# A change to a kernel

A Trainium2 kernel in Tile for eight cores. Each change is traced through the code before it is run; then its result is given, and at the end why.

## The inputs

From the reference program:

~~~python
kernel_name = 'mk_adaln_d1_jaxref_r8_30023c'
~~~

The reference program's inputs, by name, type and shape, before any split over the cores:

~~~text
L0_attn_inputs: bfloat16 [2, 1024, 512]
L0_attn_conv_w: bfloat16 [3, 512, 384]
L0_attn_conv_b: bfloat16 [384]
L0_attn_wq: bfloat16 [128, 16, 64]
L0_attn_bq: bfloat16 [16, 64]
L0_attn_wk: bfloat16 [128, 16, 64]
L0_attn_bk: bfloat16 [16, 64]
L0_attn_wv: bfloat16 [128, 16, 64]
L0_attn_bv: bfloat16 [16, 64]
L0_attn_wo: bfloat16 [16, 64, 128]
L0_attn_bo: bfloat16 [128]
L0_attn_proj_w: bfloat16 [128, 512]
L0_attn_proj_b: bfloat16 [512]
L0_ffn_base_w: bfloat16 [512, 512]
L0_ffn_base_b: bfloat16 [512]
L0_ffn_A: bfloat16 [64, 512]
L0_ffn_B: bfloat16 [16, 512, 64]
L0_ffn_router_w: bfloat16 [16, 512]
L0_c: bfloat16 [2, 512]
L0_wmod: bfloat16 [512, 3072]
~~~

## The kernel

This version passes the check below.

~~~python
import numpy as np
import concourse.bass as bass
from concourse import mybir
BF = mybir.dt.bfloat16
F32 = mybir.dt.float32
OP = mybir.AluOpType
AF = mybir.ActivationFunctionType
AX = mybir.AxisListType
NEG = -1e30
EPS = 1e-5
ALL = ("core_a", "core_b", "hbm")
def input_shard_spec():
    return {
        "L0_wmod": (None, ALL),
        "L0_ffn_B": (ALL, None, None),
        "L0_ffn_base_w": (ALL, None),
    }
def kernel(tc, ins, outs):
    nc = tc.nc
    ins = {k: v[:] for k, v in ins.items()}
    out = outs[0][:].flatten_outer_dims()
    x_d = ins["L0_attn_inputs"].flatten_outer_dims()
    with (
        tc.sbuf_pool(name="w", bufs=1) as wp,
        tc.sbuf_pool(name="a", bufs=2) as ap_,
        tc.psum_pool(name="ps", bufs=1) as pp,
    ):
        def W(name, shape, dt=BF):
            return wp.tile(shape, dt, name=name)
        def PS(tag, shape, dt=F32):
            return pp.tile(shape, dt, name=tag, tag=tag)
        def T(name, shape, dt=BF):
            return ap_.tile(shape, dt, name=name)
        everym = W("everym", [128, 8, 6], F32)
        everw = W("everw", [128, 8, 768])
        every = W("every", [128, 2, 8, 512])
        with tc.collective(
            replica_groups=[list(range(8))], shared_outs=[everym[:], everw[:], every[:]], sems=8
        ) as cc:
            with tc.manual_schedule(engines={mybir.EngineType.PE, mybir.EngineType.SP}):
                build(tc, nc, ins, out, x_d, W, PS, T, everym, everw, every, cc)
def build(tc, nc, ins, out, x_d, W, PS, T, everym, everw, every, cc):
    g = nc.gpsimd
    pe = nc.tensor
    ve = nc.vector
    ac = nc.scalar
    ac.preload_act_table_set("natural_log_exp_and_others")
    c_sb = W("c_sb", [128, 2, 4])
    ac.dma_start(out=c_sb[:], in_=ins["L0_c"].rearrange("b (p k) -> p b k", p=128))
    wm = W("wm", [128, 4, 384])
    wm_d = ins["L0_wmod"].rearrange("(p k) n -> p k n", p=128)
    ac.dma_start(out=wm[:, 0:2], in_=wm_d[:, 0:2])
    batch = ve.partition_id() // 4
    pid = nc.sync.partition_id()
    x_sb = W("x_sb", [128, 2, 512])
    for b in range(2):
        nc.sync.dma_start(out=x_sb[:, b], in_=x_d[bass.ds(pid * 256 + b * 128, 128), :])
    nc.sync.dma_start(out=wm[:, 2:4], in_=wm_d[:, 2:4])
    cw = W("cw", [128, 3, 4, 384])
    cw_d = ins["L0_attn_conv_w"].rearrange("t (k p) n -> p t k n", p=128)
    nc.sync.dma_start(out=cw[:, 1], in_=cw_d[:, 1])
    xh = W("xh", [2, 512])
    nc.sync.dma_start(out=xh[0:1, :], in_=x_d[bass.ds((pid * 256 + 2047) % 2048, 1), :])
    nc.sync.dma_start(out=xh[1:2, :], in_=x_d[bass.ds((pid * 256 + 256) % 2048, 1), :])
    tab = np.ones((8, 2), np.float32)
    tab[[0, 4], 0] = 0.0
    tab[[3, 7], 1] = 0.0
    tab_d = nc.inline_tensor(tab, name="halo_mask")
    hm = W("hm", [128, 2], F32)
    nc.sync.dma_start(out=hm[:], in_=tab_d[bass.ds(pid, 1), :].broadcast_to([128, 2]))
    late_loads = []
    def late(**kw):
        late_loads.append(nc.sync.dma_start(**kw))
    late(out=cw[:, 0], in_=cw_d[:, 0])
    Bm = W("Bm", [128, 4, 2, 64])
    B_d = ins["L0_ffn_B"].rearrange("e (c p) r -> e p c r", p=128)
    for e in range(2):
        late(out=Bm[:, :, e], in_=B_d[e])
    bw = W("bw", [64, 512])
    late(out=bw[:], in_=ins["L0_ffn_base_w"])
    late(out=cw[:, 2], in_=cw_d[:, 2])
    rows = W("rows", [36, 128])
    g.dma_start(out=rows[0:3, :], in_=ins["L0_attn_conv_b"].flatten().rearrange("(c p) -> c p", p=128))
    g.dma_start(out=rows[3:11, :], in_=ins["L0_attn_bq"].rearrange("(c h) e -> c (h e)", h=2))
    g.dma_start(out=rows[11:19, :], in_=ins["L0_attn_bk"].rearrange("(c h) e -> c (h e)", h=2))
    g.dma_start(out=rows[19:27, :], in_=ins["L0_attn_bv"].rearrange("(c h) e -> c (h e)", h=2))
    g.dma_start(out=rows[27:28, :], in_=ins["L0_attn_bo"].flatten().rearrange("(c p) -> c p", p=128))
    g.dma_start(out=rows[28:32, :], in_=ins["L0_ffn_base_b"].flatten().rearrange("(c p) -> c p", p=128))
    g.dma_start(out=rows[32:36, :], in_=ins["L0_attn_proj_b"].flatten().rearrange("(c p) -> c p", p=128))
    a2 = W("a2", [128, 512])
    late(out=a2[0:64, :], in_=ins["L0_ffn_A"])
    late(out=a2[64:128, :], in_=ins["L0_ffn_A"])
    rw = W("rw", [16, 512])
    late(out=rw[:], in_=ins["L0_ffn_router_w"])
    wq = W("wq", [128, 1024])
    wk = W("wk", [128, 1024])
    wv = W("wv", [128, 1024])
    late(out=wq[:], in_=ins["L0_attn_wq"].rearrange("d h e -> d (h e)"))
    late(out=wk[:], in_=ins["L0_attn_wk"].rearrange("d h e -> d (h e)"))
    late(out=wv[:], in_=ins["L0_attn_wv"].rearrange("d h e -> d (h e)"))
    pw = W("pw", [128, 512])
    nc.sync.dma_start(out=pw[:], in_=ins["L0_attn_proj_w"])
    wo = W("wo", [128, 8, 128])
    nc.sync.dma_start(out=wo[:], in_=ins["L0_attn_wo"].rearrange("h e w -> (h e) w").rearrange("(c p) w -> p c w", p=128))
    zero = W("zero", [128, 512])
    ve.memset(zero[:], 0.0)
    def diag(name, val, base=0.0, op=OP.not_equal):
        t = W(name, [128, 128])
        ve.memset(t[:], base)
        g.affine_select(out=t[:], in_=t[:], pattern=[[-1, 128]], compare_op=op, fill=val, base=0, channel_multiplier=1)
        return t
    ident = diag("ident", 1.0)
    nident = diag("nident", -1.0)
    mq = diag("mq", NEG, op=OP.is_ge)
    mk = W("mk", [128, 128])
    ve.memset(mk[:], 0.0)
    g.affine_select(out=mk[:], in_=mk[:], pattern=[[1, 128]], compare_op=OP.is_ge, fill=NEG, base=0, channel_multiplier=-1)
    vaug = W("vaug", [128, 2, 16, 65])
    ve.memset(vaug[:, :, :, 64:65], 1.0)
    epst = W("epst", [128, 1], F32)
    ve.memset(epst[:], EPS)
    def warm(n, cols):
        ps = PS("o", [128, 512])
        for _ in range(n):
            pe.matmul(ps[:, 0:cols], zero[:, 0:128], zero[:, 0:cols], start=True, stop=True)
    warm(9, 512)
    region = tc.manual_schedule(engines={mybir.EngineType.DVE})
    region.__enter__()
    sg = W("sg", [128, 2, 4], F32)
    ac.activation(out=sg[:], in_=c_sb[:], func=AF.Exp, scale=-1.0)
    ve.tensor_scalar(out=sg[:], in0=sg[:], scalar1=1.0, scalar2=None, op0=OP.add)
    ve.reciprocal(out=sg[:], in_=sg[:])
    sc = W("sc", [128, 2, 4])
    ve.tensor_tensor(out=sc[:], in0=sg[:], in1=c_sb[:], op=OP.mult)
    ps = PS("m0", [128, 3, 2])
    for j in range(3):
        for k in range(4):
            pe.matmul(ps[:, j, :], wm[:, k, j * 128:(j + 1) * 128], sc[:, :, k], start=(k == 0), stop=(k == 3))
    mps = ps
    def send_mod():
        msg = W("msg", [128, 6], F32)
        ve.tensor_copy(out=msg[:], in_=mps[:].rearrange("p j b -> p (j b)"))
        inc = cc.remote_dma_broadcast_einops(everym[:], msg[:], remote_sem=cc.sems[0], repeat="R p f -> S p R f")
        cc.wait_inc(cc.sems[0], inc, acquire=[everym[:]])
    def rstd(rs, var, n):
        ac.activation(out=rs, in_=var, func=AF.Ln, bias=epst[0:n])
        ac.activation(out=rs, in_=rs, func=AF.Exp, scale=-0.5)
    def normed(dst, src, mean, rs):
        ve.tensor_scalar(out=dst, in0=src, scalar1=mean, scalar2=rs, op0=OP.subtract, op1=OP.mult)
    warm(4, 256)
    xn = W("xn", [128, 2, 512])
    mvs = []
    for b in range(2):
        st = T("st", [128, 6], F32)
        mv = T("mv", [128, 2], F32)
        rs = T("rs", [128, 1], F32)
        bn = ve.bn_stats(out=st[:], in_=x_sb[:, b, :])
        if b == 1:
            send_mod()
            tc.add_manual_dep(
                late_loads[0].ins, bn.ins.name,
                mybir.DependencyInfo(mybir.DependencyClass.Sync, mybir.DependencyReason.SCHED_ONLY),
                reason="keeps the DMA queues free for the modulation exchange")
        ve.bn_aggr(out=mv[:], in_=st[:])
        rstd(rs[:], mv[:, 1:2], 128)
        mvs.append((mv, rs))
    xT = [PS("s%d" % kk, [128, 2, 256], BF) for kk in range(2)]
    for b in range(2):
        normed(xn[:, b, :], x_sb[:, b, :], mvs[b][0][:, 0:1], mvs[b][1][:])
        for k in range(4):
            pe.transpose(xT[k // 2][:, k % 2, b * 128:(b + 1) * 128], xn[:, b, k * 128:(k + 1) * 128], ident[:])
        if b == 0:
            warm(2, 256)
    th = W("th", [128, 4, 2], F32)
    ev = everym[:].rearrange("p r (j b) -> p (r j) b", b=2)
    modc = W("modc", [128, 6, 4], F32)
    ve.tensor_copy(out=modc[:].rearrange("p v k -> p (v k)"), in_=ev[:, :, bass.ds(batch, 1)].rearrange("p g o -> p (g o)"))
    ve.tensor_scalar(out=modc[:, 1:5:3, :], in0=modc[:, 1:5:3, :], scalar1=1.0, scalar2=None, op0=OP.add)
    hT = W("hT", [128, 4, 258])
    for k in (0, 2, 1, 3):
        dst = hT[:, k, 1:257]
        src = xT[k // 2][:, k % 2, :]
        if k < 2:
            ve.tensor_scalar(out=dst, in0=src, scalar1=modc[:, 1, k:k + 1], scalar2=modc[:, 0, k:k + 1], op0=OP.mult, op1=OP.add)
        else:
            ac.activation(out=dst, in_=src, func=AF.Identity, scale=modc[:, 1, k:k + 1], bias=modc[:, 0, k:k + 1])
    xnh = W("xnh", [2, 512])
    sth = W("sth", [2, 6], F32)
    mvh = W("mvh", [2, 2], F32)
    rsh = W("rsh", [2, 1], F32)
    ve.bn_stats(out=sth[:], in_=xh[:])
    ve.bn_aggr(out=mvh[:], in_=sth[:])
    rstd(rsh[:], mvh[:, 1:2], 2)
    normed(xnh[:], xh[:], mvh[:, 0:1], rsh[:])
    region.__exit__(None, None, None)
    qkv = W("qkv", [128, 3, 256])
    cps = [PS(t, [128, 256]) for t in ("m0", "m1", "o")]
    warm_done = [0]
    def conv(t, gs):
        for gq in gs:
            for k in (0, 2, 1, 3):
                pe.matmul(cps[gq][:], cw[:, t, k, gq * 128:(gq + 1) * 128], hT[:, k, t:t + 256], start=(t == 1 and k == 0), stop=(t == 2 and k == 3))
    def ffn_weights():
        wmsg = W("wmsg", [128, 768])
        tw = PS("t0", [128, 768], BF)
        for c in range(4):
            pe.transpose(tw[:, c * 128:(c + 1) * 128], Bm[:, c].rearrange("p e r -> p (e r)"), ident[:])
        for k in range(4):
            pe.transpose(tw[:, 512 + k * 64:576 + k * 64], bw[:, k * 128:(k + 1) * 128], ident[0:64, 0:64])
        ac.mul(wmsg[:, 0:512], tw[:, 0:512], 0.5)
        ac.copy(out=wmsg[:, 512:768], in_=tw[:, 512:768])
        inc = cc.remote_dma_broadcast_einops(everw[:], wmsg[:], remote_sem=cc.sems[1], repeat="R p f -> S p R f")
        cc.wait_inc(cc.sems[1], inc, acquire=[everw[:]])
    gcol = W("gcol", [128, 4, 4])
    pwg = W("pwg", [128, 512])
    gbb = W("gbb", [128, 512], F32)
    gbias = W("gbias", [128, 512], F32)
    bo2 = W("bo2", [128, 1], F32)
    AT = W("AT", [128, 4, 128])
    RT = W("RT", [128, 4, 16])
    def gate_cols():
        gates = modc[:, 2:6:3, :]
        gs = W("gs", [128, 2, 4], F32)
        ga_ = W("ga_", [128, 2, 4], F32)
        gf = W("gf", [128, 2, 4], F32)
        ve.tensor_scalar(out=gs[:], in0=gates, scalar1=0.0, scalar2=2.0, op0=OP.is_ge, op1=OP.mult)
        ve.scalar_tensor_tensor(out=ga_[:], in0=gs[:], scalar=-1.0, in1=gates, op0=OP.add, op1=OP.mult)
        ve.tensor_scalar(out=ga_[:], in0=ga_[:], scalar1=0.25, scalar2=None, op0=OP.max)
        ve.scalar_tensor_tensor(out=gf[:], in0=gs[:], scalar=-1.0, in1=ga_[:], op0=OP.add, op1=OP.mult)
        ve.tensor_copy(out=gcol[:, 0:2], in_=gf[:])
        ve.tensor_tensor(out=gcol[:, 2], in0=gf[:, 1], in1=cols[:, 28:32], op=OP.mult)
        ve.tensor_tensor(out=gcol[:, 3], in0=gf[:, 0], in1=cols[:, 32:36], op=OP.mult)
    def gate_rows(i, tag="m1"):
        ps = PS(tag, [128, 512])
        for k in range(4):
            pe.matmul(ps[:, k * 128:(k + 1) * 128], gcol[:, i, k:k + 1].broadcast_to([128, 128]), ident[:], start=True, stop=True)
        return ps
    def prep_proj():
        ps = gate_rows(0, "t0")
        gab = W("gab", [128, 512])
        ac.copy(out=gab[:], in_=ps[:])
        g.tensor_tensor(out=pwg[:], in0=pw[:], in1=gab[:], op=OP.mult)
    def prep_gb():
        ps = gate_rows(1, "s0")
        ac.copy(out=gbb[:], in_=ps[:])
        ps = gate_rows(2, "s1")
        ve.tensor_copy(out=gbias[:], in_=ps[:])
    def prep_bo():
        ps = PS("m1", [128, 1])
        for c in range(8):
            pe.matmul(ps[:], wo[:, c, :], colb[:, 19 + c:20 + c], start=(c == 0), stop=(c == 7))
        ve.tensor_tensor(out=bo2[:], in0=ps[:], in1=cols[:, 27:28], op=OP.add)
    def prep_router():
        tp = PS("t1", [128, 4, 144], BF)
        for k in range(4):
            pe.transpose(tp[:, k, 0:128], a2[:, k * 128:(k + 1) * 128], ident[:])
        for k in range(4):
            pe.transpose(tp[:, k, 128:144], rw[:, k * 128:(k + 1) * 128], ident[0:16, 0:16])
        ac.copy(out=AT[:], in_=tp[:, :, 0:128])
        ac.copy(out=RT[:], in_=tp[:, :, 128:144])
    conv(1, (0, 1))
    tph = PS("t0", [128, 4, 2], BF)
    for k in range(4):
        pe.transpose(tph[:, k, :], xnh[:, k * 128:(k + 1) * 128], ident[0:2, 0:2])
    tpb = PS("t1", [128, 36], BF)
    pe.transpose(tpb[:], rows[:], ident[0:36, 0:36])
    conv(1, (2,))
    ve.tensor_tensor(out=th[:], in0=tph[:], in1=modc[:, 1].unsqueeze(2).broadcast_to([128, 4, 2]), op=OP.mult)
    ve.tensor_tensor(out=th[:], in0=th[:], in1=modc[:, 0].unsqueeze(2).broadcast_to([128, 4, 2]), op=OP.add)
    ve.tensor_tensor(out=hT[:, :, 0:258:257], in0=th[:], in1=hm[:, 0:2].unsqueeze(1).broadcast_to([128, 4, 2]), op=OP.mult)
    cols = W("cols", [128, 36], F32)
    ve.tensor_copy(out=cols[:], in_=tpb[:])
    colb = W("colb", [128, 36])
    ve.tensor_copy(out=colb[:], in_=cols[:])
    conv(0, range(3))
    ffn_weights()
    gate_cols()
    prep_gb()
    prep_proj()
    conv(2, range(3))
    ac.activation(out=qkv[:, 0, :], in_=cps[0][:], func=AF.Identity, bias=cols[:, 0:1])
    ve.tensor_scalar(out=qkv[:, 1, :], in0=cps[1][:], scalar1=cols[:, 1:2], scalar2=None, op0=OP.add)
    ac.activation(out=qkv[:, 2, :], in_=cps[2][:], func=AF.Identity, bias=cols[:, 2:3])
    prep_router()
    qh = W("qh", [128, 8, 256])
    kh = W("kh", [128, 8, 256])
    hb = [0]
    def head_pair(dst, w, src, bias0, j, on_act):
        tag = ("s0", "s1", "t0", "t1", "m0", "m1")[hb[0] % 6]
        hb[0] += 1
        ps = PS(tag, [128, 2, 256])
        for i in range(2):
            c = 2 * j + i
            pe.matmul(ps[:, i, :], w[:, c * 128:(c + 1) * 128], qkv[:, src, :], start=True, stop=True)
        if on_act:
            for i in range(2):
                c = 2 * j + i
                ac.activation(out=dst[:, c, :], in_=ps[:, i, :], func=AF.Identity, bias=cols[:, bias0 + c:bias0 + c + 1])
        else:
            ve.tensor_tensor(
                out=dst[:, 2 * j:2 * j + 2, :], in0=ps[:],
                in1=cols[:, bias0 + 2 * j:bias0 + 2 * j + 2].unsqueeze(2).broadcast_to([128, 2, 256]), op=OP.add)
    def v_heads(b):
        ps = PS("o", [128, 2, 512])
        for hf in range(2):
            pe.matmul(ps[:, hf, :], qkv[:, 2, b * 128:(b + 1) * 128], wv[:, hf * 512:(hf + 1) * 512], start=True, stop=True)
        for hf in range(2):
            ac.copy(out=vaug[:, b, hf * 8:(hf + 1) * 8, 0:64], in_=ps[:, hf].rearrange("p (h e) -> p h e", e=64))
    OT = W("OT", [128, 2, 8, 128])
    units = [(b, hf) for b in range(2) for hf in range(2)]
    sps, tps, ms, pbs, ops = {}, {}, {}, {}, {}
    def tokens(u):
        b, hf = units[u]
        return slice(b * 128, (b + 1) * 128), hf
    def mask_s(u):
        sps[u] = [PS("s%d" % par, [128, 4, 128]) for par in range(2)]
        for par in range(2):
            pe.matmul(sps[u][par][:], ident[:], mq[:].unsqueeze(1).broadcast_to([128, 4, 128]), start=True, stop=False, skip_group_check=True)
    def qk_s(u):
        tb, hf = tokens(u)
        for i in range(4):
            for par in range(2):
                r = slice(par * 64, par * 64 + 64)
                pe.matmul(sps[u][par][:, i, :], qh[r, 4 * hf + i, tb], kh[r, 4 * hf + i, tb], start=False, stop=True, skip_group_check=True)
        ms[u] = [T("m%d" % par, [128, 4]) for par in range(2)]
        for par in range(2):
            ve.tensor_reduce(out=ms[u][par][:], in_=sps[u][par][:], op=OP.max, axis=AX.X)
    def qk_t(u):
        tb, hf = tokens(u)
        tps[u] = [PS("t%d" % par, [128, 4, 128]) for par in range(2)]
        for i in range(4):
            for par in range(2):
                r = slice(par * 64, par * 64 + 64)
                pe.matmul(tps[u][par][:, i, :], kh[r, 4 * hf + i, tb], qh[r, 4 * hf + i, tb], start=(i == 0), stop=False, skip_group_check=True)
        if u == 3:
            for par in range(2):
                pe.matmul(tps[u][par][:], ident[:], mk[:].unsqueeze(1).broadcast_to([128, 4, 128]), start=False, stop=False, skip_group_check=True)
    def sub_max(u):
        pbs[u] = [T("p%d" % par, [128, 4, 128]) for par in range(2)]
        for par in range(2):
            t, p = tps[u][par], pbs[u][par]
            for i in range(4):
                pe.matmul(t[:, i, :], ms[u][par][:, i:i + 1].broadcast_to([128, 128]), nident[:], start=False, stop=True, skip_group_check=True)
            ac.activation(out=p[:], in_=t[:], func=AF.Exp, scale=0.125)
            if u == 3:
                continue
            g.affine_select(out=p[:], in_=p[:], pattern=[[0, 4], [1, 128]], compare_op=OP.is_ge, fill=0.0, base=0, channel_multiplier=-1)
    def pv(u):
        b, hf = units[u]
        o = PS("o", [128, 2, 512])
        ov = o[:, :, 0:260].rearrange("p a (i e) -> p a i e", e=65)
        for par in range(2):
            for i in range(4):
                pe.matmul(ov[:, par, i, :], pbs[u][par][:, i, :], vaug[:, b, 8 * hf + 2 * i + par, :], start=True, stop=True)
        rc = T("rc", [128, 2, 4, 1], F32)
        ve.reciprocal(out=rc[:], in_=ov[:, :, :, 64:65])
        o_sb = T("o_sb", [128, 4, 2, 64])
        ve.tensor_tensor(out=o_sb[:].rearrange("p i a e -> p a i e"), in0=ov[:, :, :, 0:64], in1=rc[:].broadcast_to([128, 2, 4, 64]), op=OP.mult)
        ops[u] = o_sb
    def o_t(u):
        b, hf = units[u]
        tp = PS("m0", [128, 4, 128], BF)
        for i in range(4):
            pe.transpose(tp[:, i, :], ops[u][:, i].rearrange("p a e -> p (a e)"), ident[:])
        ac.copy(out=OT[:, b, 4 * hf:4 * hf + 4, :], in_=tp[:])
    out_sb = [[W("out_sb%d%d" % (b, n), [128, 256]) for n in range(2)] for b in range(2)]
    F = [dict(), dict()]
    def f_x(b):
        x1 = F[b]["x1"] = PS("s%d" % b, [128, 512])
        pe.matmul(x1[:], ident[:], x_sb[:, b, :], start=True, stop=False, skip_group_check=True)
        for k in range(4):
            pe.matmul(x1[:, k * 128:(k + 1) * 128], gcol[:, 3, k:k + 1].broadcast_to([128, 128]), ident[:], start=False, stop=False, skip_group_check=True)
    def f_wo(b):
        ps = PS("m1", [128, 128])
        for c in range(8):
            pe.matmul(ps[:], wo[:, c, :], OT[:, b, c, :], start=(c == 0), stop=(c == 7))
        oT = F[b]["oT"] = T("oT", [128, 128])
        ac.activation(out=oT[:], in_=ps[:], func=AF.Identity, bias=bo2[:])
    def f_x1(b):
        x1 = F[b]["x1"]
        pe.matmul(x1[:], F[b]["oT"][:], pwg[:], start=False, stop=True, skip_group_check=True)
        st = T("st2", [128, 6], F32)
        ve.bn_stats(out=st[:], in_=x1[:])
        mv2 = T("mv2", [128, 2], F32)
        ve.bn_aggr(out=mv2[:], in_=st[:])
        rs = T("rs2", [128, 1], F32)
        rstd(rs[:], mv2[:, 1:2], 128)
        xn2 = F[b]["xn2"] = T("xn2", [128, 512])
        normed(xn2[:], x1[:], mv2[:, 0:1], rs[:])
        x1s = F[b]["x1s"] = T("x1s", [128, 512], F32)
        ac.copy(out=x1s[:], in_=x1[:])
        g.tensor_tensor(out=x1s[:], in0=x1s[:], in1=gbias[:], op=OP.add)
    def f_h2(b):
        tp = [PS("t%d" % kk, [128, 2, 128], BF) for kk in range(2)]
        for k in range(4):
            pe.transpose(tp[k // 2][:, k % 2, :], F[b]["xn2"][:, k * 128:(k + 1) * 128], ident[:])
        h2 = F[b]["h2"] = T("h2", [128, 4, 128])
        for k in range(4):
            src = tp[k // 2][:, k % 2, :]
            if k < 2:
                ve.tensor_scalar(out=h2[:, k, :], in0=src, scalar1=modc[:, 4, k:k + 1], scalar2=modc[:, 3, k:k + 1], op0=OP.mult, op1=OP.add)
            else:
                ac.activation(out=h2[:, k, :], in_=src, func=AF.Identity, scale=modc[:, 4, k:k + 1], bias=modc[:, 3, k:k + 1])
    def f_router(b):
        h2 = F[b]["h2"]
        lg = PS(("m0", "t0")[b], [128, 16])
        for k in range(4):
            pe.matmul(lg[:], h2[:, k, :], RT[:, k, :], start=(k == 0), stop=(k == 3))
        rp = PS(("m1", "t1")[b], [128, 128])
        for k in range(4):
            pe.matmul(rp[:], AT[:, k, :], h2[:, k, :], start=(k == 0), stop=(k == 3))
        resT = F[b]["resT"] = T("resT", [128, 128])
        ac.copy(out=resT[:], in_=rp[:])
        top = T("top", [128, 8], F32)
        ve.max(out=top[:], in_=lg[:])
        ngm = T("ngm", [128, 1], F32)
        ve.tensor_scalar(out=ngm[:], in0=top[:, 0:1], scalar1=-1.0, scalar2=None, op0=OP.mult)
        ex = T("ex", [128, 16], F32)
        ac.activation(out=ex[:], in_=lg[:], func=AF.Exp, bias=ngm[:])
        k1 = T("k1", [128, 16], F32)
        ve.tensor_scalar(out=k1[:], in0=lg[:], scalar1=top[:, 1:2], scalar2=None, op0=OP.is_ge)
        kp = T("kp", [128, 16], F32)
        ve.tensor_scalar(out=kp[:], in0=k1[:], scalar1=1e-6, scalar2=None, op0=OP.add)
        dn = T("dn", [128, 1], F32)
        we = T("we", [128, 16], F32)
        ve.scalar_tensor_tensor(out=we[:], in0=ex[:], scalar=1.0, in1=kp[:], op0=OP.mult, op1=OP.mult, accum_out=dn[:])
        ve.reciprocal(out=dn[:], in_=dn[:])
        cmb = F[b]["cmb"] = T("cmb", [128, 16])
        ve.scalar_tensor_tensor(out=cmb[:], in0=ex[:], scalar=dn[:], in1=k1[:], op0=OP.mult, op1=OP.mult)
    def f_base(b):
        if b == 0:
            o = PS("o", [128, 2, 512])
            F[b]["y"] = [o[:, n, 0:256] for n in range(2)]
        else:
            F[b]["y"] = [PS("s%d" % n, [128, 256])[:] for n in range(2)]
        for n in range(2):
            for k in range(4):
                pe.matmul(F[b]["y"][n], F[b]["h2"][:, k, :], everw[:, 4 * n:4 * n + 4, 512 + k * 64:576 + k * 64], start=(k == 0), stop=False)
    def f_gate(b):
        G = F[b]["G"] = [T("G%d" % hf, [128, 4, 128]) for hf in range(2)]
        rb = F[b]["resT"][:].unsqueeze(1).broadcast_to([128, 4, 128])
        for hf in range(2):
            cp = PS("m%d" % hf, [128, 4, 128])
            for jj in range(4):
                for i in range(2):
                    e = 8 * hf + 2 * jj + i
                    pe.matmul(cp[64 * i:64 * i + 64, jj, :], F[b]["cmb"][:, e:e + 1].broadcast_to([128, 64]), ident[:], start=True, stop=True)
            if hf == 0:
                for q in range(2):
                    ve.tensor_tensor(out=G[hf][:, 2 * q:2 * q + 2], in0=cp[:, 2 * q:2 * q + 2], in1=rb[:, 2 * q:2 * q + 2], op=OP.mult)
            else:
                cs = T("cs", [128, 4, 128])
                ac.copy(out=cs[:], in_=cp[:])
                ve.tensor_tensor(out=G[hf][:], in0=cs[:], in1=rb, op=OP.mult)
    def f_y(b, n):
        y = F[b]["y"][n]
        cs = slice(n * 256, (n + 1) * 256)
        for j in range(8):
            pe.matmul(y, F[b]["G"][j // 4][:, j % 4, :], everw[:, j, cs], start=False, stop=(j == 7))
        yg = T("yg", [128, 256], F32)
        ve.tensor_tensor(out=yg[:], in0=y, in1=gbb[:, cs], op=OP.mult)
        ve.tensor_tensor(out=out_sb[b][n][:], in0=yg[:], in1=F[b]["x1s"][:, cs], op=OP.add)
    for j in range(2):
        head_pair(qh, wq, 0, 3, j, j == 1)
    for j in range(2):
        head_pair(kh, wk, 1, 11, j, j == 1)
    mask_s(0)
    qk_s(0)
    for j in range(2, 4):
        head_pair(qh, wq, 0, 3, j, True)
    for j in range(2, 4):
        head_pair(kh, wk, 1, 11, j, j == 3)
    v_heads(0)
    mask_s(1)
    qk_s(1)
    qk_t(0)
    sub_max(0)
    v_heads(1)
    mask_s(2)
    qk_s(2)
    qk_t(1)
    sub_max(1)
    pv(0)
    mask_s(3)
    qk_s(3)
    qk_t(2)
    sub_max(2)
    pv(1)
    o_t(0)
    prep_bo()
    f_x(0)
    qk_t(3)
    sub_max(3)
    o_t(1)
    pv(2)
    f_wo(0)
    f_x(1)
    o_t(2)
    pv(3)
    f_x1(0)
    o_t(3)
    f_wo(1)
    f_h2(0)
    f_x1(1)
    f_router(0)
    f_base(0)
    f_h2(1)
    f_gate(0)
    f_router(1)
    f_y(0, 0)
    f_y(0, 1)
    f_gate(1)
    f_base(1)
    f_y(1, 0)
    f_y(1, 1)
    pieces = []
    for b in range(2):
        parts = b + 1
        for n in range(2):
            for q in range(parts):
                pieces.append((b, slice(n * 256, (n + 1) * 256), n, slice(q * (128 // parts), (q + 1) * (128 // parts)), cc.sems[2 + len(pieces)]))
    for arm in tc.SwitchCoreId([mybir.EngineType.Pool], n=128):
        if arm.logical % 8 != 0:
            for b, cs, n, pr, sem in pieces:
                cc.remote_dma_broadcast_einops(every[pr, b, :, cs], out_sb[b][n][pr, :], remote_sem=sem, repeat="R p f -> S p R f")
    outv = out.rearrange("(r b p) d -> b p r d", r=8, b=2)
    for b, cs, n, pr, sem in pieces:
        cc.wait_inc(sem, 14, acquire=[every[pr, b, :, cs]])
        if pr.start == 0:
            nc.scalar.dma_start(out=out[b * 128:(b + 1) * 128, cs], in_=out_sb[b][n][:])
        nc.sync.dma_start(out=outv[b][pr, 1:8, cs], in_=every[pr, b, 1:8, cs])
~~~

## The check

Each version is built for the chip and then run in the instruction-level simulator with its race detector on. The run must end, and the outputs must be finite and agree with the reference within bounds. A version can fail by a data race, a semaphore race, a deadlock, NaN or inf, wrong values, a read of memory that it has not written, or a refusal by the build. The simulator fills memory that was never written with NaN and refuses most reads of bytes that still belong to an earlier tile. Tile gives a tile its slot at its first write; tiles of one tag take their slots in the order in which the code first writes them, while other ready work may be reordered; a deadlock over slots is found when the kernel is built.

## Change 1, to the kernel above

~~~diff
--- before.py
+++ after.py
@@ -50,7 +50,6 @@
     wm = W("wm", [128, 4, 384])
     wm_d = ins["L0_wmod"].rearrange("(p k) n -> p k n", p=128)
     ac.dma_start(out=wm[:, 0:2], in_=wm_d[:, 0:2])
-    batch = ve.partition_id() // 4
     pid = nc.sync.partition_id()
     x_sb = W("x_sb", [128, 2, 512])
     for b in range(2):
@@ -126,6 +125,7 @@
     warm(9, 512)
     region = tc.manual_schedule(engines={mybir.EngineType.DVE})
     region.__enter__()
+    batch = ve.partition_id() // 4
     sg = W("sg", [128, 2, 4], F32)
     ac.activation(out=sg[:], in_=c_sb[:], func=AF.Exp, scale=-1.0)
     ve.tensor_scalar(out=sg[:], in0=sg[:], scalar1=1.0, scalar2=None, op0=OP.add)
@@ -193,8 +193,9 @@
     rstd(rsh[:], mvh[:, 1:2], 2)
     normed(xnh[:], xh[:], mvh[:, 0:1], rsh[:])
     region.__exit__(None, None, None)
+    warm(8, 256)
     qkv = W("qkv", [128, 3, 256])
-    cps = [PS(t, [128, 256]) for t in ("m0", "m1", "o")]
+    cps = [PS(t, [128, 256]) for t in ("m0", "m1", "s0")]
     warm_done = [0]
     def conv(t, gs):
         for gq in gs:
@@ -241,7 +242,7 @@
         ac.copy(out=gab[:], in_=ps[:])
         g.tensor_tensor(out=pwg[:], in0=pw[:], in1=gab[:], op=OP.mult)
     def prep_gb():
-        ps = gate_rows(1, "s0")
+        ps = gate_rows(1, "o")
         ac.copy(out=gbb[:], in_=ps[:])
         ps = gate_rows(2, "s1")
         ve.tensor_copy(out=gbias[:], in_=ps[:])
@@ -258,13 +259,14 @@
             pe.transpose(tp[:, k, 128:144], rw[:, k * 128:(k + 1) * 128], ident[0:16, 0:16])
         ac.copy(out=AT[:], in_=tp[:, :, 0:128])
         ac.copy(out=RT[:], in_=tp[:, :, 128:144])
-    conv(1, (0, 1))
+    conv(1, (0, 1, 2))
+    warm(6, 256)
     tph = PS("t0", [128, 4, 2], BF)
     for k in range(4):
         pe.transpose(tph[:, k, :], xnh[:, k * 128:(k + 1) * 128], ident[0:2, 0:2])
     tpb = PS("t1", [128, 36], BF)
     pe.transpose(tpb[:], rows[:], ident[0:36, 0:36])
-    conv(1, (2,))
+    warm(3, 256)
     ve.tensor_tensor(out=th[:], in0=tph[:], in1=modc[:, 1].unsqueeze(2).broadcast_to([128, 4, 2]), op=OP.mult)
     ve.tensor_tensor(out=th[:], in0=th[:], in1=modc[:, 0].unsqueeze(2).broadcast_to([128, 4, 2]), op=OP.add)
     ve.tensor_tensor(out=hT[:, :, 0:258:257], in0=th[:], in1=hm[:, 0:2].unsqueeze(1).broadcast_to([128, 4, 2]), op=OP.mult)
@@ -519,13 +521,16 @@
         for n in range(2):
             for q in range(parts):
                 pieces.append((b, slice(n * 256, (n + 1) * 256), n, slice(q * (128 // parts), (q + 1) * (128 // parts)), cc.sems[2 + len(pieces)]))
-    for arm in tc.SwitchCoreId([mybir.EngineType.Pool], n=128):
+    outv = out.rearrange("(r b p) d -> b p r d", r=8, b=2)
+    for arm in tc.SwitchCoreId([mybir.EngineType.Pool, mybir.EngineType.SP], n=128):
         if arm.logical % 8 != 0:
             for b, cs, n, pr, sem in pieces:
                 cc.remote_dma_broadcast_einops(every[pr, b, :, cs], out_sb[b][n][pr, :], remote_sem=sem, repeat="R p f -> S p R f")
-    outv = out.rearrange("(r b p) d -> b p r d", r=8, b=2)
-    for b, cs, n, pr, sem in pieces:
-        cc.wait_inc(sem, 14, acquire=[every[pr, b, :, cs]])
-        if pr.start == 0:
-            nc.scalar.dma_start(out=out[b * 128:(b + 1) * 128, cs], in_=out_sb[b][n][:])
-        nc.sync.dma_start(out=outv[b][pr, 1:8, cs], in_=every[pr, b, 1:8, cs])
+            for b, cs, n, pr, sem in pieces:
+                cc.wait_inc(sem, 14, acquire=[every[pr, b, :, cs]])
+        else:
+            for b, cs, n, pr, sem in pieces:
+                if pr.start == 0:
+                    nc.sync.dma_start(out=out[b * 128:(b + 1) * 128, cs], in_=out_sb[b][n][:])
+                cc.wait_inc(sem, 14, acquire=[every[pr, b, :, cs]])
+                nc.sync.dma_start(out=outv[b][pr, 1:8, cs], in_=every[pr, b, 1:8, cs])
~~~

### Trace

1. The diff, hunk by hunk.
   - `batch = ve.partition_id() // 4` moves from the top to just after `region.__enter__()`, so it lies inside the DVE manual region.
   - `warm(8, 256)` is added after `region.__exit__`, on tag "o".
   - `cps[2]` moves from tag "o" to "s0".
   - `gate_rows(1, ...)` in `prep_gb` moves from "s0" to "o".
   - `conv(1, (0, 1, 2))` becomes one call. `warm(6, 256)` precedes the `tph`/`tpb` transposes and `warm(3, 256)` replaces `conv(1, (2,))`.
   - `outv` moves up. The switch covers Pool and SP. The waits go into both arms, the output DMAs only into the `logical % 8 == 0` arm, and the own-rows DMA goes from ACT to SP.

2. `batch`. Its only reader is `ev[:, :, bass.ds(batch, 1)]` in the copy into `modc`. That line is on the Vector engine and later in the same region, so the name is bound and the register is written first. Nothing between the old and new place uses `batch`. Closed.

3. PSUM space. "o" is sized by `PS("o", [128, 2, 512])`, 4096 bytes, two banks. m0, m1, s0, s1, t0, t1 take one bank each: 2 + 6 = 8 of 8 banks. `cps[2]` is 256 × 4 = 1024 bytes in s0, whose maximum stays at 2048 bytes. `gate_rows` is 2048 bytes inside o. No tag grows.

4. Tag s0 in order of first write: `xT[0]`, `cps[2]`, then `head_pair` with hb = 0, then `mask_s(0)`.
   - Could `cps[2]` overwrite `xT[0]` before it is read? Its readers are the two Vector `tensor_scalar` lines for `hT[:, 0]` and `hT[:, 1]`.
   - Conv group 0 already runs k = 0, 2, 1, 3 and reads all of `hT[:, k, 1:257]`. PE is in the manual schedule, so by the first write of group 2 both readers are done. Tile's release of the slot orders it as well.
   - At the other end, the first `head_pair` matmul into s0 needs the release of `cps[2]`, whose last reader is `ac.activation(out=qkv[:, 2, :], in_=cps[2][:]...)`.
   - That reader needs `conv(2, range(3))` and `cols`. Both come before `head_pair` on PE, so no wait points backward.

5. Accumulation in `cps[2]`: t = 1, k = 0 has start; stop falls at t = 2, k = 3. Between them come twelve matmuls of conv 0, four of them into group 2, the warm matmuls, and the transposes and gate matmuls.
   - Does any of these clear the bits of bank s0? The Trainium skill's PSUM page says a first matmul clears the bits of the whole 2 KiB bank on the quadrants that it writes.
   - The warm matmuls and `gate_rows(1, "o")` start groups in o. `gate_rows(2, "s1")`, `tph`, `tw` and `gate_rows(0, "t0")` use s1 and t0; `tpb` uses t1. None uses s0, m0 or m1 while the three conv groups are open.
   - The old `gate_rows(1, "s0")` would have fallen into the open group's bank, and it is the line that moved. The two tag moves match each other.

6. Tag o in order: warm(9), warm(4), warm(2), warm(8), warm(6), warm(3), the gate rows, `v_heads(0)`, `v_heads(1)`, `pv`.
   - Each warm tile is only written, by PE, so it is free once those matmuls finish. Each writes `ps[:, 0:256]` from `zero`, which a memset filled; nobody reads the product.
   - The gate rows fill all four 128-column pieces, and `ac.copy(out=gbb[:], in_=ps[:])` reads 512 columns, every one of them written.
   - `v_heads(0)` then needs that ACT copy. The copy depends on `gcol`, made by `gate_cols()` from `modc` and `cols`; neither depends on an o tile written later. No cycle.

7. The merged conv 1 and the halo. `conv(1, ...)` reads columns 1 to 256 of `hT`, all written by the four modulation lines. `conv(0, ...)` reads columns 0 to 255, and `conv(2, ...)` reads 2 to 257. Columns 0 and 257 come from `hT[:, :, 0:258:257]`, still before conv 0 in the code. `tph` reads `xnh`, made in the region. The reorder moves no read ahead of its write.

8. The exchange. Pieces: b = 0 gives 2, b = 1 gives 2 × 2, so 6, on sems[2] to sems[7]; `sems=8` covers them.
   - Seven cores broadcast each piece, and the constant 14 equals 7 senders at 2 each. That count was met on every core before and the sends are unchanged.
   - In a non-zero arm all six sends precede all six waits. Core 0 sends nothing and only waits. Even if a wait holds up Pool or SP, every send of that core was issued first, so no ring of cores forms.
   - Each semaphore is waited for once on each core, in exactly one arm, for 14. The increments and waits stay balanced.

9. Do the core 0 reads stay ordered? `every[pr, b, 1:8, cs]` is read right after `cc.wait_inc(..., acquire=[every[pr, b, :, cs]])` in the same arm. First piece: partitions 0 to 128, b = 0, columns 0 to 256, sems[2]. Middle piece, index 3: partitions 64 to 128, b = 1, n = 0, sems[5]. Last: partitions 64 to 128, b = 1, n = 1, sems[7]. The slices match in wait and read. Which engine carries the wait is not printed; the acquire names the bytes that the following DMA reads.

10. The own-rows DMA moves to SP and reads `out_sb[b][n]`, written on the Vector engine; Tile tracks that dependency. It runs only for `pr.start == 0`, once per (b, n), over all 128 partitions. DRAM rows: own rows are r = 0, and `1:8` covers the rest, so the writes are disjoint. SP may issue plain SBUF-to-DRAM DMAs.

11. Do cores 1 to 7 lose a needed output? Before, every core wrote its own `out_sb` to `out[b * 128:(b + 1) * 128]`, which is rank 0's place. On core 3 those rows would hold core 3's tokens. The earlier version passed, so only core 0's result can be the compared one, and core 0 still writes all eight ranks. Nothing else reads `out`.

12. Weighing. No fault is certain on any schedule shown. The conv group moved into s0 is closed by the matching move of the gate rows to o. The riskiest new access is the SP read of `every` inside the arm, closed by the `cc.wait_inc(sem, 14, acquire=...)` line before it. The remaining doubt is how the builder treats waits placed in switch arms, which the printed lines do not show. The forecast is a pass.

Verdict before the run: it passes the check (chance of passing: 75 in 100).

### Result

The version passed the check.

## Why change 1 passed

A near version failed with a semaphore race:

~~~text
concourse.bass_interp.WorkerRaceCondition: Worker process crashed during simulation: 3 (exit code 1), 4 (exit code 1), 5 (exit code 1), 6 (exit code 1), 7 (exit code 1), 8 (exit code 1)
Worker 3 raised bass_rust.SemaphoreRace: SP (I-5169) waits for semaphore $103 collective_2_88 >= 14, which counts Pool (I-2620) (incremented it to 16), but core 2 (I-1013), which incremented it to 2, is not ordered after it: on hardware it may land before the wait and be what the wait sees instead.
(The other workers' errors are in this exception's `raised`, and on stderr.)
~~~

From that version to this one:

~~~diff
--- before.py
+++ after.py
@@ -527,4 +527,6 @@
             for b, cs, n, pr, sem in pieces:
                 cc.remote_dma_broadcast_einops(every[pr, b, :, cs], out_sb[b][n][pr, :], remote_sem=sem, repeat="R p f -> S p R f")
+            for b, cs, n, pr, sem in pieces:
+                cc.wait_inc(sem, 14, acquire=[every[pr, b, :, cs]])
         else:
             for b, cs, n, pr, sem in pieces:
~~~

The likeliest break was the output exchange, where one loop of `cc.wait_inc(sem, 14, ...)` became two, one per switch arm. The rule comes from the tools' settled facts: `cc.wait_inc` declares that a semaphore will gain a count, and where arms declare different totals, the join pads the smaller up to the largest.

The near version lacks exactly the two added lines, so its `logical % 8 != 0` arm declares 0 against 14 in the `else` arm. The join then has to add 14 on cores other than core 0. The message fits: Pool (I-2620) "incremented it to 16", which is core 2's 2 plus a pad of 14. The SP wait for 14 counts that pad, while core 2's remote increment is ordered after neither that pad nor the wait. That Pool's increment is the pad is likely; the message does not call it so.

With the two lines both arms declare 14 on each of six semaphores, so no pad is made. The seven senders give 7 × 2 = 14. In core 0's arm `acquire=[every[pr, b, :, cs]]` makes each output DMA that reads `every` wait for its piece. In the PSUM part, `gate_rows(1, "o")` keeps s0 free for `cps[2]`.

On a chip. No chip run of this version is shown, and a pass in the simulator leaves that open.

The trace in hindsight. The forecast was right. Step 8 decided it with "The increments and waits stay balanced", but without the join's padding, so the need for the loop in the sending arm was not explained.

Step 8, false: "Each semaphore is waited for once on each core, in exactly one arm". In the sending arm the call executes nothing and no later access there uses `every`; the count is waited for only at the kernel's end.

Step 5, false: the old gate rows "would have fallen into the open group's bank". With one s0 slot that tile would wait for the release of `cps[2]`, which needs `conv(2, range(3))` later on PE: a slot deadlock (not run).

Step 6, false: "Each writes `ps[:, 0:256]`". The call `warm(9, 512)` writes all 512 columns, and the step's list of o tiles leaves out the one that `f_base(0)` writes after `pv`; neither slip changes the conclusion.

Step 11 infers which core's output is compared; that is a guess. The pass settles step 12's doubt about waits in arms, in the simulator.

To carry over. When `cc.wait_inc` declarations move into the arms of a core switch, total them per semaphore in every arm: an arm that declares less is padded at the join, and the pad can race with real remote increments.
